# A change to a kernel

A Trainium2 kernel in raw Bass. Each change is traced through the code before it is run; then its result is given, and at the end why.

## The inputs

From the reference program:

~~~python
kernel_name = 'mk_xattn_ffn_d1_seqx_r8_af38a8'
~~~

The reference program's inputs, by name, type and shape:

~~~text
x: float32 [16, 256, 128]
ctx_1024: float32 [16, 1601, 128]
L0_xattn_q_w: float32 [128, 128]
L0_xattn_q_b: float32 [128]
L0_xattn_k_w: float32 [128, 128]
L0_xattn_k_b: float32 [128]
L0_xattn_v_w: float32 [128, 128]
L0_xattn_v_b: float32 [128]
L0_xattn_o_w: float32 [128, 128]
L0_xattn_o_b: float32 [128]
L0_ffn_router_w: float32 [8, 128]
L0_ffn_w1: float32 [8, 128, 512]
L0_ffn_w2: float32 [8, 512, 128]
~~~

## The kernel

This version passes the check below. Parts that the changes do not touch are left out, as marked.

~~~python
from contextlib import ExitStack
import numpy as np
import concourse.bass as bass
from concourse import mybir
F32 = mybir.dt.float32
F32R = mybir.dt.float32r
BF16 = mybir.dt.bfloat16
I32 = mybir.dt.int32
U32 = mybir.dt.uint32
ALU = mybir.AluOpType
ACT = mybir.ActivationFunctionType
AX = mybir.AxisListType.X
P = 128
BATCHES = 16
TOKENS = 256
CONTEXT = 1601
DIM = 128
HEADS = 16
HD = DIM // HEADS
BLOCK = 64
TILES = TOKENS // P
GROUPS = HEADS // 4
UNITS = GROUPS * TILES
EXPERTS = 8
HIDDEN = 512
ALL = BATCHES * TOKENS
CAPACITY = int(1.25 * ALL * 2 / EXPERTS) + 1
QUEUE = 1344
INIT_P = 64
INIT_R = QUEUE // INIT_P
USED = 1284
ROW = DIM + 2
# ... lines 33 to 43 left out
TAIL = USED - CAPACITY + 1
LEFT = EXPERTS * TAIL
CHUNKS = [512, 512, USED - 1024]
# ... lines 47 to 53 left out
WQ, WQR, WK, WKR, WV, WO, WR = (n * DIM for n in range(7))
WEIGHTS = WR + EXPERTS
def build(nc, x, ctx_in, weights, col_bias, row_bias, consts, consts16, q_rows, k_rows, w1, w2, out):
    scr_q = nc.dram_tensor("q_scratch", [2, MASK_ROW, HEADS * TOKENS], BF16).ap()
    scr_k = nc.dram_tensor("k_scratch", [2, FLAG_ROW, HEADS * TOKENS], BF16).ap()
    queues = nc.dram_tensor("queues", [EXPERTS * QUEUE + 4 * TOKENS, ROW], F32).ap()
# ... lines 60 to 65 left out
    with es:
        def sb(name, shape, dt=F32):
            return es.enter_context(nc.sbuf_tensor(name, shape, dt))
# ... lines 69 to 83 left out
        count = sb("count", [P, EXPERTS])
# ... lines 85 to 117 left out
        rows = two("rows", [P, 2, TILES, ROW])
        base = two("base", [P, TILES, DIM])
# ... lines 120 to 123 left out
        chosen = sb("chosen", [P, 2, TILES, EXPERTS])
        both16 = sb("both16", [P, TILES, EXPERTS], BF16)
        place = sb("place", [P, TILES, EXPERTS])
        over = sb("over", [P, TILES, EXPERTS])
        place2 = sb("place2", [P, TILES, EXPERTS])
# ... lines 129 to 135 stand in the diff
        tokf = two("tokf", [P, 11])
        same = sb("same", [P, 2, 2 * P])
        twice = sb("twice", [P, 2])
        twice_far = sb("twice_far", [P, 2])
        spare_i = sb("spare_i", [P, 11], I32)
# ... lines 141 to 158 left out
        left_work = sb("left_work", [LEFT, 12])
        left_index = sb("left_index", [LEFT, 1], I32)
        left_same = sb("left_same", [LEFT, LEFT])
        left_yT = sb("left_yT", [P, LEFT])
        left_ys = sb("left_ys", [LEFT, 2, DIM])
# ... lines 164 to 170 stand in the diff
            tags_set rowcopy_s base_s tok_s base_out0 base_out1 xn2t_mm xn2t_s logit_mm top_s exp_gate gate_s both_s prefix_mm ranked
            router indexed xs_cleared past_dve past_pool past_sp scattered0 scattered1
            xs_first xs_rest xs_in vacant_s tags_s left_in left_set left_kept left_mm left_weighed left_ready left_added w_in w_hi w_lo xt2_mm xt_hi xt_lo up_mm silu_s h_hi h_lo down_mm yt_s yt_mm ys_s said_mm found paired meet_mm met added0 added1 added2""".split():
            S[name] = sem(name)
        block = es.enter_context(nc.Block())
        def after(eng, name, per, batch, n=None):
            n = per if n is None else n
            if isinstance(batch, int):
                if batch >= BATCHES:
                    batch, n = BATCHES - 1, per
                if batch * per + n <= 0:
                    return
            eng.wait_ge(S[name], batch * per + n)
        def after_same(eng, name, per, par, pair, ahead):
            n = pair + (par + ahead) // 2
            if not isinstance(n, int) or n >= 0:
# ... lines 187 to 192 left out
        def on(batch):
            return not isinstance(batch, int) or 0 <= batch < BATCHES
        FIRST, LOOP, END, LAST = -4, 2, 10, 18
        def steps(eng, body):
            for k in range(FIRST, LOOP):
                body(k, k % 2, k // 2)
            with eng.Fori(0, (END - LOOP) // 2) as n:
                body(n * 2 + LOOP, 0, n + LOOP // 2)
                body(n * 2 + (LOOP + 1), 1, n + LOOP // 2)
# ... lines 202 to 206 left out
        def chunk_done(eng, name, per, e, c, n=None):
            n = per if n is None else n
            v = (e * NCH + c) * per + n
            if isinstance(e, int) and v <= 0:
# ... lines 211 to 218 left out
        def _(sp):
            def load_x(j, par):
# ... lines 221 to 226 left out
                sp.dma_start(xin[par][:], x[j, :, :].rearrange("(t p) c -> p t c", p=P)).then_inc(S["x_in"], 16)
            def load_context(j, par):
# ... lines 229 to 232 left out
                sp.dma_start(cin[par][:], ctx_in[j, 0:TOKENS, :].rearrange("(t p) c -> p t c", p=P)).then_inc(S["c_in"], 16)
            load_x(0, 0)
            load_context(0, 0)
            sp.dma_start(cst[:], consts).then_inc(S["consts_in"], 16)
            sp.dma_start(wts[:], weights).then_inc(S["consts_in"], 16)
            sp.dma_start(cbias[:], col_bias).then_inc(S["consts_in"], 16)
            sp.dma_start(rbias[:], row_bias.unsqueeze(0).to_broadcast([P, DIM])).then_inc(S["consts_in"], 16)
            sp.dma_start(cst16[:], consts16).then_inc(S["consts_in"], 16)
            sp.dma_start(mask_rows[MASK_ROW:P, 0, :], q_rows[MASK_ROW - FLAG_ROW:, :]).then_inc(S["masks_in"], 16)
            sp.dma_start(mask_rows[MASK_ROW:P, 1:3, :], k_rows[MASK_ROW - FLAG_ROW:, :, :]).then_inc(S["masks_in"], 16)
            load_x(1, 1)
            for n in range(2):
                sp.dma_start(scr_q[n, FLAG_ROW:MASK_ROW, :].rearrange("r (h t) -> r h t", h=HEADS),
                             q_rows[0:MASK_ROW - FLAG_ROW, :].unsqueeze(1).to_broadcast(
                                 [MASK_ROW - FLAG_ROW, HEADS, TOKENS])).then_inc(S["pack_rows_in"], 16)
                for v in range(2):
# ... lines 249 to 264 stand in the diff
                to = (scr_q, scr_k)[s][par, 0:FLAG_ROW, :].rearrange("(n d) (h t) -> (d h) n t", n=PAIRS, h=HEADS)
                if s == 0:
                    for quarter in range(4):
                        after(sp, f"packed{quarter}", 32, j - 2)
                        apart(sp, "past_sp")
                    after(sp, "part3", 1, j)
                    apart(sp, "past_sp")
                    for part, at, times in ((0, 0, 3), (1, 3, 2), (2, 5, 1)):
                        sp.dma_start(to[:, at:at + times, :],
                                     parts[:, part, 0, :].unsqueeze(1).to_broadcast([P, times, TOKENS])
# ... lines 275 to 278 left out
            def pack(j, par, quarter):
# ... lines 280 to 290 left out
                sp.dma_start(k_pack[par][0:FLAG_ROW, :, hs, :].rearrange("p v h t -> p v (h t)"),
                             scr_k[par, :, cs].unsqueeze(1).to_broadcast([FLAG_ROW, 2, 4 * TOKENS])
# ... lines 293 to 300 left out
            def body(k, par, pair):
                other = 1 - par
                if isinstance(k, int) and k == -2:
                    sp.wait_ge(S["pack_rows_in"], PACK_ROWS)
# ... lines 305 to 309 left out
                if not (isinstance(k, int) and k == FIRST):
                    if not (isinstance(k, int) and k == FIRST + 1):
# ... lines 312 to 315 left out
                if on(k - 2):
                    after(sp, "base_s", 1, k - 2)
                    sp.dma_start(out[bass.ds((k - 2) * TOKENS, TOKENS), :].rearrange("(t p) c -> p t c", p=P),
                                 base[par][:]).then_inc(S[f"base_out{par}"], 16)
                if on(k):
                    after(sp, "x1_s", 1, k - 2)
                    apart(sp, "past_sp")
                    after(sp, "xr_in", 16, k - 1)
# ... lines 324 to 331 stand in the diff
                    return
                if not isinstance(e, int) or e >= 2:
                    sp.wait_ge(S["tags_s"], (e - 1) * 2)
                    apart(sp, "past_sp")
                chunk_done(sp, "xt2_mm", 1, e - 1, 0)
                apart(sp, "past_sp")
                start = e * QUEUE
                full = queues[bass.ds(start, 10 * P), :].rearrange("(p t) c -> p t c", t=10)
                if isinstance(e, int) and e == 0:
                    sp.dma_start(xs[par][:, 0:4, :], full[:, 0:4, :]).then_inc(S["xs_first"], 16)
                    sp.dma_start(xs[par][:, 4:10, :], full[:, 4:10, :]).then_inc(S["xs_rest"], 16)
                else:
                    sp.dma_start(xs[par][:, 0:10, :], full).then_inc(S["xs_in"], 16)
                sp.dma_start(xs[par][0:USED - 10 * P, 10, :],
                             queues[bass.ds(start + 10 * P, USED - 10 * P), :]
                             ).then_inc(S["xs_rest" if isinstance(e, int) and e == 0 else "xs_in"], 16)
            def load_weights(e, par):
                if isinstance(e, int) and e >= EXPERTS:
                    return
                if not isinstance(e, int) or e >= 2:
                    sp.wait_ge(S["w_lo"], (e - 1) * 2)
                    apart(sp, "past_sp")
                if not isinstance(e, int) or e >= 1:
# ... lines 355 to 360 left out
            for n in range(2):
                sp.wait_ge(S[f"scattered{n}"], BATCHES // 2 * 2 * TILES * 16)
            load_expert(0, 0)
            for e in range(EXPERTS):
                sp.dma_start(left[TAIL * e:TAIL * (e + 1), :], queues[e * QUEUE + 10 * P:e * QUEUE + USED, DIM:DIM + 2]
                             ).then_inc(S["left_in"], 16)
            def body2(e, par):
# ... lines 368 to 375 stand in the diff
            sp.wait_ge(S["left_added"], 16)
        @block.tensor
        def _(pe):
            def mm(o, l, r, start=True, stop=True):
                return nc.tensor.matmul(o, l, r, start=start, stop=stop)
            ab, bb, cb = bank[0:2], bank[2:4], bank[4]
            m0, m1, m2 = bank[5:8]
            def readers(k, *waits):
                for name, per, batch, n in (waits if isinstance(k, int) else waits[-1:]):
# ... lines 385 to 387 left out
            def m0_read(k, n):
                readers(k, *in_turn(n, [("v_s", 1, k + 1, 1), ("norm_s", 2, k - 1, 1), ("roped_q", 2, k + 3, 2),
                                        ("ranked", 1, k - 2, 1)],
                                    [("v_s", 1, k, 1), ("norm_s", 2, k - 2, 1), ("roped_q", 2, k + 2, 2),
                                     ("ranked", 1, k - 3, 1)]))
# ... lines 393 to 402 left out
            def scores_by_query(j, par, u):
# ... lines 404 to 409 left out
                for hj in range(4):
                    for odd in range(2):
                        i, h = 2 * i2 + odd, 4 * hg + hj
                        ks = max(0, BLOCK * (i - 1))
                        last = mm(ab[u % 2][BLOCK * odd:BLOCK * odd + BLOCK, hj * P:(hj + 1) * P],
                                  q_pack[par][:, h, BLOCK * i:BLOCK * (i + 1)], k_pack[par][:, odd, h, ks:ks + P])
                last.then_inc(S["a_mm"], 1)
            def scores_by_key(j, par, u):
# ... lines 418 to 423 left out
                for hj in range(4):
                    for odd in range(2):
                        i, h = 2 * i2 + odd, 4 * hg + hj
                        ks = max(0, BLOCK * (i - 1))
                        last = mm(bb[u % 2][:, hj * P + odd * BLOCK:hj * P + (odd + 1) * BLOCK],
                                  k_pack[par][:, odd, h, ks:ks + P], q_pack[par][:, h, BLOCK * i:BLOCK * (i + 1)])
                last.then_inc(S["b_mm"], 1)
            def weigh_values(j, par, u):
# ... lines 432 to 439 left out
                for odd in range(2):
                    i = 2 * i2 + odd
                    for hj in range(4):
                        col = (hg % 2) * TOKENS + BLOCK * i
                        last = mm(cb[32 * hj:32 * hj + 32, col:col + BLOCK],
                                  v_sb[par][:, KEY_TILE[i], 4 * hg + hj, :],
                                  probs[u % 2][:, hj * P + odd * BLOCK:hj * P + (odd + 1) * BLOCK])
                last.then_inc(S["pv_mm"], 1)
            def values(k, par):
                j = k + 1
                if on(j):
                    m0_read(k, 0)
                    after(pe, "xct_s", 1, j)
                    for a in range(3):
                        last = mm(m0[:, a * P:(a + 1) * P], xcT[1 - par][:, TOKENS + BLOCK * a:TOKENS + BLOCK * a + P],
                                  wts[:, WV:WV + DIM])
                    last.then_inc(S["v_mm"], 1)
# ... lines 457 to 463 left out
            def inputs_across(k, par):
                j = k + 3
                if on(j):
                    m1_read(k, 1)
                    after(pe, "xn1_s", 2, j)
                    after(pe, "c_in", 16, j)
                    for t in range(TILES):
                        nc.tensor.transpose(m1[:, t * P:(t + 1) * P], xn1[1 - par][:, t, :], ident)
                    for t in range(TILES):
                        last = nc.tensor.transpose(m1[:, (2 + t) * P:(3 + t) * P], cin[1 - par][:, t, :], ident)
                    last.then_inc(S["xt_mm"], 1)
# ... lines 475 to 481 left out
            def context_across(k, par, t):
                j = k - 1
                if on(j):
                    (m0_read if t == 0 else m1_read)(k, 1 + t)
                    after(pe, "csb_s", 2, j)
                    for g in range(GROUPS):
                        last = nc.tensor.transpose((m0, m1)[t][:, g * P:(g + 1) * P],
                                                   csb[1 - par][:, g, t * P:(t + 1) * P], ident)
                    last.then_inc(S["ct_mm"], 1)
            def body(k, par, pair):
                if isinstance(k, int) and k == -1:
                    pe.wait_ge(S["obias_s"], 1)
                for u in range(UNITS):
# ... lines 495 to 497 left out
                    else:
                        if isinstance(k, int) and -2 <= k < 0:
                            pe.wait_ge(S["masks_made"], 3 * (k + 3))
# ... lines 501 to 506 left out
                    if u == 2:
                        if on(k - 2):
                            m2_read(k, 0)
                            after(pe, "xn2_s", 2, k - 2)
                            for t in range(TILES):
                                last = nc.tensor.transpose(m2[:, t * P:(t + 1) * P], rows[par][:, 0, t, 0:DIM], ident)
                            last.then_inc(S["xn2t_mm"], 1)
                        context_across(k, par, 0)
                        context_across(k, par, 1)
                        if on(k - 2):
                            m2_read(k, 1)
                            for t in range(TILES):
                                last = mm(m2[:, t * EXPERTS:(t + 1) * EXPERTS], xn2T[:, t * P:(t + 1) * P],
                                          wts[:, WR:WR + EXPERTS])
                            last.then_inc(S["logit_mm"], 1)
# ... lines 522 to 526 left out
                    if u == 5:
                        if on(k - 1):
                            m1_read(k, 4)
                            after(pe, "norm_s", 2, k - 1)
                            for t in range(TILES):
                                last = nc.tensor.transpose(m1[:, t * P:(t + 1) * P], ctxn[:, t, :], ident)
                            last.then_inc(S["ctxt_mm"], 1)
# ... lines 534 to 541 left out
                    if u == 6 and on(k - 1):
                        m2_read(k, 3)
                        after(pe, "ctxt_s", 1, k - 1)
                        if isinstance(k, int) and k == 1:
                            pe.wait_ge(S["bias_made"], 4)
                        mm(m2[:, 0:TOKENS], ones16[0:BIAS_ROWS, :], bias_rows[:].rearrange("p t c -> p (t c)"), True, False)
                        for t in range(TILES):
                            last = mm(m2[:, t * P:(t + 1) * P], ctxT[:, t * P:(t + 1) * P], wts[:, WO:WO + DIM], False, t == TILES - 1)
                        last.then_inc(S["y_mm"], 1)
# ... lines 551 to 554 left out
            pe.wait_ge(S["consts_in"], CONST_LOADS)
            mm(cb[:, 0:DIM], cbias[:, 4:5].to_broadcast([P, P]), wts[:, WO:WO + DIM]).then_inc(S["vbias_mm"], 1)
            steps(pe, body)
            up, downs, xt, yt = bank[0:4], (bank[4], bank[7]), bank[5], bank[6]
            def rows_across(e, par, c):
                c0 = e * NCH + c
# ... lines 561 to 571 stand in the diff
                for t, col, n in tiles_of(c):
                    last = nc.tensor.transpose(xt[:, col:col + n], xs[par][0:n, t, 0:DIM], ident[0:n, 0:n])
                last.then_inc(S["xt2_mm"], 1)
            def hidden(e, par, c, sp_):
                n = CHUNKS[c]
                chunk_done(pe, "xt_lo", 1, e, c)
                if c == 0:
                    pe.wait_ge(S["w_lo"], 2 * e + 2)
                for f in range(FC):
                    chunk_done(pe, "h_hi", FC, e, c - 1, f + 1)
                    for i, (a, b) in enumerate(((0, 0), (1, 0), (0, 1))):
                        last = mm(up[f][:, 0:n], w1p[par][:, a, f * P:(f + 1) * P], xTp[sp_][:, b, 0:n], i == 0, i == 2)
                    last.then_inc(S["up_mm"], 1)
            def out_of_hidden(e, par, c, sp_):
# ... lines 586 to 590 left out
                for f in range(FC):
                    chunk_done(pe, "h_lo", FC, e, c, f + 1)
                    for i, (a, b) in enumerate(((0, 0), (1, 0), (0, 1))):
                        last = mm(down[:, 0:n], w2p[par][:, a, f, :], hidp[sp_][:, b, f, 0:n],
                                  f == 0 and i == 0, f == FC - 1 and i == 2)
                last.then_inc(S["down_mm"], 1)
            def results_across(e, c, sp_):
# ... lines 598 to 603 left out
                if c == 2 and meets(e + 1):
                    for i in range(2):
                        mm(yt[:, (2 + i) * P:(3 + i) * P], tokf[e % 2][:, 8 + i:9 + i].to_broadcast([P, P]), ident
                           ).then_inc(S["said_mm"], 1)
                for t, col, n in full_tiles(c):
                    last = nc.tensor.transpose(yt[0:n, (col // P) * DIM:(col // P + 1) * DIM], yT[sp_][:, col:col + n], ident)
                last.then_inc(S["yt_mm"], 1)
            def meeting_rows(e):
                chunk_done(pe, "ys_s", 1, e, 0)
                for r in range(2):
                    for i in range(2):
                        last = mm(yt[:, r * P:(r + 1) * P], same[:, i, r * P:(r + 1) * P], ys[0][:, i, :], i == 0, i == 1)
                last.then_inc(S["meet_mm"], 1)
            def body2(e, par):
                first = isinstance(e, int) and e == 0
                for c in range(NCH):
# ... lines 620 to 629 left out
                    elif not first:
                        out_of_hidden(e - 1, 1 - par, NCH - 1, 1 - s)
                    if c < 2 and not first:
# ... lines 633 to 637 left out
            pe.wait_ge(S["scattered0"], BATCHES // 2 * 2 * TILES * 16)
# ... lines 639 to 647 left out
            mm(up[0][0:LEFT, 0:LEFT], left_work[:, 0:1].to_broadcast([LEFT, LEFT]), ident[0:LEFT, 0:LEFT]
# ... lines 649 to 656 left out
        def _(act):
# ... lines 658 to 677 left out
            def body(k, par, pair):
                copy_maxima(k, 1)
                exponentials(k, par, 0)
                if isinstance(k, int) and k == -1:
                    act.wait_ge(S["v_ones"], 4)
# ... lines 683 to 698 left out
                if on(k - 2):
                    after(act, "xn2_s", 2, k - 2)
                    nc.scalar.copy(rows[par][:, 1, :, 0:DIM], rows[par][:, 0, :, 0:DIM]).then_inc(S["rowcopy_s"], 1)
# ... lines 702 to 705 left out
                if on(k - 2):
                    after(act, "top_s", 1, k - 2)
                    nc.scalar.activation(rows[par][:, :, :, DIM], diff[:].unsqueeze(1).to_broadcast([P, 2, TILES]), ACT.Exp
# ... lines 709 to 725 left out
            def split_rows(e, c, s):
                if isinstance(e, int) and e >= EXPERTS:
# ... lines 728 to 731 left out
            def split_weights(e, par):
                if isinstance(e, int) and e >= EXPERTS:
# ... lines 734 to 738 left out
            def copy_results(e, c, s):
# ... lines 740 to 743 left out
                if c == NCH - 1:
                    nc.scalar.copy(left_yT[:, TAIL * e:TAIL * (e + 1)], downs[s][:, n:n + TAIL]).then_inc(S["left_kept"], 1)
            act.wait_ge(S["half_set"], 1)
# ... lines 747 to 749 left out
            def body2(e, par):
                first = isinstance(e, int) and e == 0
                for c in range(NCH):
# ... lines 753 to 769 left out
                    elif not first:
# ... lines 771 to 776 left out
        def _(dve):
# ... lines 778 to 789 left out
            def maximum_parts(j, par, half, n):
# ... lines 791 to 793 left out
                if n == 0:
                    after(dve, "max_s", UNITS, j, 4 * half + 4)
                    after(dve, "mt_mm", 2, j - 1, half + 1)
                    v.tensor_scalar(max_parts[half][:, 0, :, :], src, -1.0, None, ALU.mult).then_inc(S["mparts"], 1)
                else:
                    after(dve, "mparts", 4, j, 2 * half + 1)
                    v.scalar_tensor_tensor(max_parts[half][:, 1, :, :], src, -1.0, max_parts[half][:, 0, :, :],
                                           ALU.mult, ALU.subtract).then_inc(S["mparts"], 1)
            def norm1(k, par, n):
# ... lines 803 to 805 left out
                if n == 0:
                    after(dve, "x_in", 16, j)
# ... lines 808 to 810 left out
                elif n == 1:
# ... lines 812 to 817 left out
                elif n == 2:
                    after(dve, "mv1_s", 2, j)
                    after(dve, "rstd1_s", 1, j - 1)
                    v.tensor_scalar(var1[:], mv1[:, :, 1], EPS, None, ALU.add).then_inc(S["var1_s"], 1)
                else:
                    after(dve, "rstd1_s", 1, j)
                    after(dve, "xt_mm", 1, j - 2)
                    for t in range(TILES):
                        v.tensor_scalar(xn1[par][:, t, :], xin[par][:, t, :], mv1[:, t, 0:1], rstd1[:, t:t + 1],
                                        ALU.subtract, ALU.mult).then_inc(S["xn1_s"], 1)
            def norm2(k, par, n):
# ... lines 829 to 836 left out
                elif n == 1:
# ... lines 838 to 843 left out
                else:
                    after(dve, "mv2_s", 2, j)
                    after(dve, "rstd2_s", 1, j - 1)
                    v.tensor_scalar(var2[:], mv2[:, :, 1], EPS, None, ALU.add).then_inc(S["var2_s"], 1)
            def normalise_result(k, par, pair, t):
# ... lines 849 to 851 left out
                if t == 0:
                    after(dve, "rstd2_s", 1, j)
                    after_same(dve, "scattered", 64, par, pair, -4)
                    after_same(dve, "base_out", 16, par, pair, -4)
                v.tensor_scalar(rows[par][:, 0, t, 0:DIM], x1[par][:, t, :], mv2[:, t, 0:1], rstd2[:, t:t + 1],
                                ALU.subtract, ALU.mult).then_inc(S["xn2_s"], 1)
            def context(k):
# ... lines 859 to 868 left out
                for t in range(TILES):
                    after(dve, "rec_s", 2, j, t + 1)
                    v.tensor_tensor(ctxn[:, t, :].rearrange("p (h c) -> p h c", c=HD), sums[t][:, :, 0:HD],
                                    recip[t][:].unsqueeze(2).to_broadcast([P, HEADS, HD]), ALU.mult
                                    ).then_inc(S["norm_s"], 1)
            def rope(k, name, mms, m, which, c0, b0, i):
# ... lines 875 to 879 left out
                v.scalar_tensor_tensor((straight, turned)[i][:, which, :], m[:, i * TOKENS:(i + 1) * TOKENS],
                                       cbias[:, b0 + i:b0 + i + 1], cst[:, c0 + i * TOKENS:c0 + (i + 1) * TOKENS],
                                       ALU.add, ALU.mult).then_inc(S[name], 1)
            def route(k, par, n):
# ... lines 884 to 888 left out
                def need(count):
                    after(dve, "router", ROUTER, j, count)
# ... lines 891 to 897 left out
                elif n == 1:
# ... lines 899 to 903 left out
                elif n == 2:
# ... lines 905 to 907 left out
                    done(v.tensor_tensor(chosen[:],
                                         cst[:, EXPERT:EXPERT + 8].unsqueeze(1).unsqueeze(1).to_broadcast([P, 2, TILES, 8]),
                                         top_index[:, :, 0:2].rearrange("p t s -> p s t").unsqueeze(3).to_broadcast(
                                             [P, 2, TILES, 8]), ALU.is_equal))
                elif n == 3:
                    need(3)
                    after(dve, "prefix_mm", 1, j - 1)
                    v.tensor_tensor(both16[:], chosen[:, 0, :, :], chosen[:, 1, :, :], ALU.add).then_inc(S["both_s"], 1)
                elif n == 4:
                    after(dve, "prefix_mm", 1, j)
                    dve.wait_ge(S["counted"], 5)
                    after(dve, "ranked", 1, j - 1)
                    done(v.tensor_tensor(place[:], m0[:, 0:16].rearrange("p (t e) -> p t e", t=TILES),
                                         count[:].unsqueeze(1).to_broadcast([P, TILES, EXPERTS]), ALU.add))
                    need(4)
                    done(v.tensor_tensor(over[:], place[:], cst[:, LIMIT:LIMIT + 8].unsqueeze(1).to_broadcast(
                        [P, TILES, EXPERTS]), ALU.is_ge))
                    v.tensor_tensor(count[:], count[:], m0[:, 16:24], ALU.add).then_inc(S["ranked"], 1)
                elif n == 5:
                    need(5)
                    done(v.scalar_tensor_tensor(place2[:], over[:], FAR, place[:], ALU.mult, ALU.add))
                elif n == 6:
                    need(6)
                    done(v.tensor_tensor(picked[:], chosen[:], place2[:].unsqueeze(1).to_broadcast(
                        [P, 2, TILES, EXPERTS]), ALU.mult))
                else:
                    need(7)
                    with nc.allow_low_precision(reason="places are whole numbers below 2**24"):
# ... lines 936 to 938 left out
            def masks(n):
                if n == 0:
                    dve.wait_ge(S["masks_in"], 32)
                for dst, src in ((q_pack[n], 0), (k_pack[n][:, 0], 1), (k_pack[n][:, 1], 2)):
                    v.tensor_copy(dst[MASK_ROW:P], mask_rows[MASK_ROW:P, src, :].unsqueeze(1).to_broadcast(
                        [P - MASK_ROW, HEADS, TOKENS])).then_inc(S["masks_made"], 1)
            def start():
                dve.wait_ge(S["vbias_mm"], 1)
                v.tensor_tensor(rbias[:], rbias[:], cb[:, 0:DIM], ALU.add).then_inc(S["obias_s"], 1)
            def bias_parts(n):
                dve.wait_ge(S["obias_s"], 1)
                if n == 0:
                    v.memset(bias_rows[:], 0.0).then_inc(S["bias_made"], 1)
                    v.tensor_copy(rbias16[:, 0, :], rbias[:]).then_inc(S["bias_s"], 1)
                    dve.wait_ge(S["bias_s"], 1)
                    v.tensor_tensor(rbias_rest[:, 0, :], rbias[:], rbias16[:, 0, :], ALU.subtract).then_inc(S["bias_s"], 1)
                    dve.wait_ge(S["bias_s"], 2)
                    v.tensor_copy(rbias16[:, 1, :], rbias_rest[:, 0, :]).then_inc(S["bias_s"], 1)
                    dve.wait_ge(S["bias_s"], 3)
                    v.tensor_tensor(rbias_rest[:, 1, :], rbias_rest[:, 0, :], rbias16[:, 1, :], ALU.subtract
                                    ).then_inc(S["bias_s"], 1)
                else:
                    dve.wait_ge(S["bias_s"], 4)
                    dve.wait_ge(S["bias_made"], 1)
                    for row, src in ((0, rbias), (32, rbias_rest[:, 0, :]), (64, rbias_rest[:, 1, :])):
                        v.tensor_copy(bias_rows[row:row + 1, :, :],
                                      src[row:row + 1, :].unsqueeze(1).to_broadcast([1, TILES, DIM])
                                      ).then_inc(S["bias_made"], 1)
            def body(k, par, pair):
# ... lines 968 to 988 left out
                if isinstance(k, int) and k == FIRST:
# ... lines 990 to 992 left out
                if isinstance(k, int) and -3 <= k < -1:
                    masks(k + 3)
                if isinstance(k, int) and -1 <= k < 1:
# ... lines 996 to 1003 left out
                if on(k - 1):
# ... lines 1005 to 1007 left out
                    v.tensor_tensor(x1[other][:].rearrange("p t c -> p (t c)"),
                                    xres[other][:].rearrange("p t c -> p (t c)"), m2[:, 0:TOKENS], ALU.add
# ... lines 1010 to 1017 left out
            def rest_of_rows(e, c, s):
                if isinstance(e, int) and e >= EXPERTS:
# ... lines 1020 to 1022 left out
                                ALU.subtract).then_inc(S["xt_lo"], 1)
            def rest_of_weights(e, par):
                if isinstance(e, int) and e >= EXPERTS:
                    return
                dve.wait_ge(S["w_hi"], 2 * e + 2)
                v.tensor_tensor(w1p[par][:, 1, :], w1raw[par][:], w1p[par][:, 0, :].bitcast(F32), ALU.subtract
# ... lines 1029 to 1040 stand in the diff
                weight, tag = xs[par][:, :, DIM], xs[par][:, :, DIM + 1]
                def done(ins):
                    ins.then_inc(S["vacant_s"], 1)
                done(v.tensor_scalar(total[0][:], weight, 1.0, None, ALU.add))
                done(v.scalar_tensor_tensor(vacant[:], tag, 0.0, spare[:], ALU.is_equal, ALU.mult))
                done(v.scalar_tensor_tensor(number[:], tag, -1.0, tag, ALU.mult, ALU.max))
                done(v.scalar_tensor_tensor(share[:], tag, 0.0, weight, ALU.is_ge, ALU.max))
                dve.wait_ge(S["vacant_s"], e * 6 + 1)
                apart(dve, "past_dve")
                done(v.reciprocal(total[1][:], total[0][:]))
                dve.wait_ge(S["vacant_s"], e * 6 + 4)
                apart(dve, "past_dve")
                done(v.scalar_tensor_tensor(tokf[par][:], number[:], -1.0, vacant[:], ALU.add, ALU.add))
                dve.wait_ge(S["vacant_s"], e * 6 + 5)
                apart(dve, "past_dve")
                v.tensor_tensor(row_gate[par][:], share[:], total[1][:], ALU.mult).then_inc(S["tags_s"], 1)
                dve.wait_ge(S["vacant_s"], e * 6 + 6)
                apart(dve, "past_dve")
                v.tensor_copy(row_token[par][:], tokf[par][:]).then_inc(S["tags_s"], 1)
            def find_meetings(e, par):
# ... lines 1061 to 1071 left out
                v.tensor_tensor(twice_far[:], twice[:], spare[:, 0:2], ALU.mult).then_inc(S["paired"], 1)
# ... lines 1073 to 1078 left out
            def add_meetings(e):
                dve.wait_ge(S["meet_mm"], e - 1)
                chunk_done(dve, "ys_s", 1, e - 1, NCH - 1)
                v.tensor_tensor(ys[2][:].rearrange("p t c -> p (t c)"), ys[2][:].rearrange("p t c -> p (t c)"),
                                yt[:, 0:2 * P], ALU.add).then_inc(S["met"], 1)
            def weigh_results(e, par, c, s):
                chunk_done(dve, "yt_mm", 1, e, c)
                if isinstance(e, int) or c == 0:
                    dve.wait_ge(S["tags_s"], 2 * e + 2)
                if not isinstance(e, int) or e >= 1:
                    dve.wait_ge(S[f"added{c}"], e * (16 * len(full_tiles(c))))
                full = full_tiles(c)
                t0, m = full[0][0], len(full)
                v.tensor_tensor(ys[c][:, 0:m, :], yt[:, 0:m * DIM].rearrange("p (t c) -> p t c", c=DIM),
                                row_gate[par][:, t0:t0 + m].unsqueeze(2).to_broadcast([P, m, DIM]), ALU.mult
# ... lines 1094 to 1100 left out
            def left_tags():
                dve.wait_ge(S["left_in"], 16 * EXPERTS)
                weight, tag = left[:, 0:1], left[:, 1:2]
                step(v.scalar_tensor_tensor(number_l, tag, -1.0, tag, ALU.mult, ALU.max), 1)
                step(v.tensor_scalar(total_l, weight, 1.0, None, ALU.add), 2)
                step(v.reciprocal(recip_l, total_l), 3)
                step(v.scalar_tensor_tensor(share_l, tag, 0.0, weight, ALU.is_ge, ALU.max), 4)
                step(v.tensor_tensor(gate_l, share_l, recip_l, ALU.mult), 5)
                step(v.tensor_scalar(none_l, tag, 0.0, FAR, ALU.is_equal, ALU.mult), 6)
            def left_results():
                dve.wait_ge(S["left_mm"], 1)
                step(v.tensor_scalar(left_same[:], up0[0:LEFT, 0:LEFT], number_l, None, ALU.is_equal), 7)
                with nc.allow_low_precision(reason="counts of rows"):
                    step(v.reduce_sum(twice_l, left_same[:], AX), 8)
                step(v.tensor_scalar(twice_l, twice_l, 1.5, FAR, ALU.is_ge, ALU.mult), 9)
                step(v.scalar_tensor_tensor(far_l, left[:, 1:2], 0.0, twice_l, ALU.is_lt, ALU.mult), 10)
                step(v.tensor_tensor(far_l, far_l, none_l, ALU.max), 11)
                step(v.scalar_tensor_tensor(far_l, number_l, -1.0, far_l, ALU.add, ALU.add), 12)
                step(v.tensor_tensor(left_index[:], far_l, spare[0:LEFT, 0:1], ALU.min), 13)
                dve.wait_ge(S["left_mm"], 2)
                v.tensor_tensor(left_ys[:, 0, :], up1[0:LEFT, 0:DIM], gate_l.to_broadcast([LEFT, DIM]), ALU.mult
                                ).then_inc(S["left_weighed"], 1)
# ... lines 1123 to 1129 stand in the diff
                for c in range(NCH):
                    s = (par * NCH + c) % 2
                    for f in range(FC):
                        if f == 2:
                            if c < NCH - 1:
                                rest_of_rows(e, c + 1, 1 - s)
# ... lines 1136 to 1141 left out
                        v.tensor_tensor(hidp[s][:, 1, f, 0:CHUNKS[c]], hid[s][:, f, 0:CHUNKS[c]],
                                        hidp[s][:, 0, f, 0:CHUNKS[c]].bitcast(F32), ALU.subtract
                                        ).then_inc(S["h_lo"], 1)
                    if c < 2 and not first:
                        weigh_results(e - 1, 1 - par, c + 1, s)
                    if c == 2 and meets(e):
# ... lines 1148 to 1153 stand in the diff
                            find_meetings(e, par)
                    if first and c == 2:
                        left_tags()
            dve.wait_ge(S["spare_made"], 2)
            experts(dve, body2)
# ... lines 1159 to 1163 left out
        @block.gpsimd
        def _(pool):
            g = nc.gpsimd
            g.memset(half_neg[:], -0.5).then_inc(S["half_set"], 1)
            g.memset(empty[:], 0.0).then_inc(S["init_made"], 1)
# ... lines 1169 to 1174 stand in the diff
                    after(pool, "var1_s", 1, j)
                    after(pool, "xn1_s", 2, j - 1)
# ... lines 1177 to 1183 stand in the diff
                after(pool, "tok_s", 1, j)
# ... lines 1185 to 1192 stand in the diff
                        pool.wait_ge(S[f"scattered{1 - par}"], (BATCHES // 2 - 1) * 2 * TILES * 16)
                        between(1 - par)
            def start():
                for n in range(2):
                    g.memset(v_sb[n][:], 0.0).then_inc(S["v_ones"], 1)
                for n in range(2):
                    g.memset(xs[n][:, 10, :], 0.0).then_inc(S["xs_cleared"], 1)
                pool.wait_ge(S["v_ones"], 2)
                for n in range(2):
                    g.memset(v_sb[n][:, :, :, HD:2 * HD], 1.0).then_inc(S["v_ones"], 1)
                pool.wait_ge(S["consts_in"], CONST_LOADS)
                g.tensor_copy(count[:], cst[:, START:START + 8]).then_inc(S["counted"], 1)
                for n in range(2):
                    for choice in range(2):
                        g.tensor_scalar(nowhere[n][:, choice * TILES:(choice + 1) * TILES], cst[:, TOK:TOK + TILES], 2.0,
                                        float(EXPERTS * QUEUE + 2 * TOKENS * n + choice), ALU.mult, ALU.add
                                        ).then_inc(S["counted"], 1)
                for n in range(2):
                    for choice, sign in enumerate((1.0, -1.0)):
                        g.tensor_scalar(rows[n][:, choice, :, DIM + 1], cst[:, TOK:TOK + TILES], sign,
                                        sign * (1 + TOKENS * (n - 2)), ALU.mult, ALU.add).then_inc(S["tags_set"], 1)
# ... lines 1214 to 1216 left out
            def body(k, par, pair):
                last_steps = isinstance(k, int) and k >= BATCHES
                def base_of_output():
                    g.tensor_tensor(base[par][:], x1[par][:], rows[par][:, 0, :, 0:DIM], ALU.add).then_inc(S["base_s"], 1)
                def token_numbers(p):
                    g.tensor_tensor(rows[p][:, :, :, DIM + 1], rows[p][:, :, :, DIM + 1], tag_step[:], ALU.add
                                    ).then_inc(S["tok_s"], 1)
                if on(k - 2):
# ... lines 1225 to 1228 left out
                    if not last_steps or k == BATCHES:
                        token_numbers(par)
                if isinstance(k, int) and k == FIRST:
                    scale_of_input(k + 4)
                    start()
                if on(k + 3):
# ... lines 1235 to 1238 left out
                    g.tensor_tensor(qk[:], straight[:], turned[:], ALU.add).then_inc(S["qk_s"], 1)
# ... lines 1240 to 1250 left out
                    rows_out(k, par, token_numbers)
                else:
                    scale_of_input(k + 5)
                if last_steps and on(k - 2):
                    base_of_output()
# ... lines 1256 to 1262 stand in the diff
                    chunk_done(pool, "ys_s", 1, e, c)
                    if c == 0:
                        pool.wait_ge(S["tags_s"], 2 * e + 2)
                    if c == 0 and meets(e):
                        pool.wait_ge(S["added0"], e * (16 * len(full_tiles(0))))
                        pool.wait_ge(S["added1"], e * (16 * len(full_tiles(1))))
                        pool.wait_ge(S["paired"], 3 * (e - 1))
                    elif c == 0 and e > 0:
# ... lines 1271 to 1274 left out
                    for t, col, n in full_tiles(c):
# ... lines 1276 to 1278 left out
                        g.indirect_dma_start(out, bass.IndirectOffsetOnAxis(
                            ap=row_token[par][0:n, t:t + 1], axis=0),
                            ys[c][0:n, col // P, :], None, compute_op=ALU.add).then_inc(S[f"added{c}"], 16)
# ... lines 1282 to 1284 left out
            g.indirect_dma_start(out, bass.IndirectOffsetOnAxis(ap=left_index[:, 0:1], axis=0),
                                 left_ys[:, 1, :], None, compute_op=ALU.add).then_inc(S["left_added"], 16)
            pool.wait_ge(S["left_added"], 16)
def shape_constants():
# ... lines 1289 to 1301 left out
    c[:, LIMIT:LIMIT + 8] = e * QUEUE + CAPACITY
    c[:, START:START + 8] = e * QUEUE
# ... lines 1304 to 1321 left out
def kernel(x, ctx_1024, L0_xattn_q_w, L0_xattn_q_b, L0_xattn_k_w, L0_xattn_k_b, L0_xattn_v_w, L0_xattn_v_b,
# ... lines 1323 to 1345 left out
    out = nc.dram_tensor("out", [ALL + QUEUE, DIM], F32, kind="ExternalOutput").ap()
    build(nc, *ins, out)
    r = run_bass_kernel_spmd(nc, [arrays], core_ids=[0])
    return r.results[0]["out"][:ALL].reshape(BATCHES, TOKENS, DIM)
~~~

## The check

Each version is built for the chip and then run in the instruction-level simulator with its race detector on. The run must end, and the outputs must be finite and agree with the reference within bounds. A version can fail by a data race, a semaphore race, a deadlock, NaN or inf, wrong values, a read of memory that it has not written, or a refusal by the build. The simulator fills memory that was never written with NaN and refuses most reads of bytes that still belong to an earlier tile. The race detector takes semaphore waits and drains, with what follows from them, as order. Queue order serves between TensorE's matmuls and transposes, except in the row-tile case below; on another engine it does not order a compute instruction's write after an earlier compute instruction's read, whatever the distance. It also counts as data races, when nothing orders them, two engines on one PSUM bank and 32-partition quadrant, reads included; two matmuls from different row tiles of one tiling mode into one bank and quadrant; and two Pool instructions in which different Q7 cores both read or both write the same 16 partitions, the cores being counted from each operand's start partition. A wait on an engine's compute instruction covers its earlier compute instructions. Most reads of SBUF or PSUM bytes last written under another tensor's name are refused, padding included.

## Change 1, to the kernel above

~~~diff
--- before.py
+++ after.py
@@ -129,7 +129,11 @@
         picked = sb("picked", [P, 2, TILES, EXPERTS])
         index = two("index", [P, 2 * TILES], I32)
         mask_rows = sb("mask_rows", [P, 3, TOKENS], BF16)
-        empty = sb("empty", [INIT_P, INIT_R, ROW])
+        empty = sb("empty", [EXPERTS, TAIL, ROW])
+        slot_i = sb("slot_i", [P, EXPERTS, 10], I32)
+        slot = sb("slot", [P, EXPERTS, 10])
+        filled = sb("filled", [P, EXPERTS, 10])
+        keep = sb("keep", [P, EXPERTS, 10], I32)
         xs = two("xs", [P, 11, ROW])
         row_gate = two("row_gate", [P, 11])
         row_token = two("row_token", [P, 11], I32)
@@ -164,7 +168,7 @@
         hid = two("hid", [P, FC, 512])
         hidp = two("hidp", [P, 2, FC, 512], F32R)
         S = {}
-        for name in """consts_in masks_in pack_rows_in masks_made vbias_mm obias_s x_in c_in bias_s bias_made init_made spare_made init_out dump_out v_ones counted half_set
+        for name in """consts_in masks_in pack_rows_in masks_made vbias_mm obias_s x_in c_in bias_s bias_made init_made spare_made init_out slots_made filled_s keep_s xs_kept v_ones counted half_set
             stats1_s mv1_s var1_s rstd1_s xn1_s xt_mm xct_s q_mm k_mm roped_q roped_k qk_s part1 rest_s part2 part3
             scr_w packed0 packed1 packed2 packed3 a_mm max_s mparts mt_mm mt_s m_packed0 m_packed1 v_mm v_s b_mm prob_s pv_mm csb_s
             ct_mm rec_s norm_s ctxt_mm ctxt_s y_mm xr_in x1_s stats2_s mv2_s var2_s rstd2_s xn2_s
@@ -249,16 +253,10 @@
                     sp.dma_start(k_pack[n][FLAG_ROW:MASK_ROW, v, :, :],
                                  k_rows[0:MASK_ROW - FLAG_ROW, v, :].unsqueeze(1).to_broadcast(
                                      [MASK_ROW - FLAG_ROW, HEADS, TOKENS])).then_inc(S["pack_rows_in"], 16)
-            def empty_queues(first, last):
-                for e in range(first, last):
-                    sp.dma_start(queues[e * QUEUE:(e + 1) * QUEUE, :].rearrange("(p r) c -> p r c", p=INIT_P),
-                                 empty[:]).then_inc(S["init_out"], 16)
             load_context(1, 1)
             sp.wait_ge(S["init_made"], 1)
-            sp.dma_start(out[ALL:ALL + QUEUE, :].rearrange("(p r) c -> p r c", p=INIT_P),
-                         empty[:, :, 0:DIM]).then_inc(S["dump_out"], 16)
-            empty_queues(0, 2)
-            REST_OF_QUEUES = [(2, 4), (4, 6), (6, 7), (7, 8)]
+            tails = queues[0:EXPERTS * QUEUE, :].rearrange("(e r) c -> e r c", e=EXPERTS)[:, 10 * P:USED, :]
+            sp.dma_start(tails, empty[:]).then_inc(S["init_out"], 16)
             def parts_out(j, par, s):
                 if not on(j):
                     return
@@ -324,8 +322,6 @@
                     apart(sp, "past_sp")
                     sp.dma_start(xres[par][:], x[k, :, :].rearrange("(t p) c -> p t c", p=P)).then_inc(S["xr_in"], 16)
                 pack(k + 2, par, 2)
-                if isinstance(k, int) and -2 <= k < LOOP:
-                    empty_queues(*REST_OF_QUEUES[k + 2])
             steps(sp, body)
             def load_expert(e, par):
                 if isinstance(e, int) and e >= EXPERTS:
@@ -368,8 +364,7 @@
                 load_weights(e + 1, 1 - par)
                 load_expert(e + 1, 1 - par)
             experts(sp, body2)
-            sp.wait_ge(S["init_out"], 16 * EXPERTS)
-            sp.wait_ge(S["dump_out"], 16)
+            sp.wait_ge(S["init_out"], 16)
             for n in range(2):
                 sp.wait_ge(S[f"base_out{n}"], 16 * BATCHES // 2)
             added_all(sp, EXPERTS)
@@ -561,11 +556,11 @@
                 if c == 0:
                     if isinstance(e, int) and e >= EXPERTS:
                         return
-                    if isinstance(e, int) and e == 0:
-                        pe.wait_ge(S["xs_first"], 16)
-                    else:
+                    pe.wait_ge(S["xs_kept"], e + 2 if e else 1)
+                    if e:
                         pe.wait_ge(S["xs_in"], e * 32)
                 if isinstance(e, int) and e == 0 and c == 1:
+                    pe.wait_ge(S["xs_kept"], 2)
                     pe.wait_ge(S["xs_rest"], 32)
                 chunk_done(pe, "xt_hi", 1, e, c - 1)
                 chunk_done(pe, "xt_lo", 1, e, c - 1)
@@ -1029,12 +1024,28 @@
                                 ).then_inc(S["w_lo"], 1)
                 v.tensor_tensor(w2p[par][:, 1, :, :], w2raw[par][:], w2p[par][:, 0, :, :].bitcast(F32), ALU.subtract
                                 ).then_inc(S["w_lo"], 1)
-            def tags(e, par):
-                if isinstance(e, int) and e == 0:
+            def places():
+                after(dve, "ranked", 1, BATCHES - 1)
+                dve.wait_ge(S["slots_made"], 2)
+                v.tensor_tensor(filled[:], slot[:], count[:].unsqueeze(2).to_broadcast([P, EXPERTS, 10]), ALU.is_lt
+                                ).then_inc(S["filled_s"], 1)
+                dve.wait_ge(S["filled_s"], 1)
+                v.tensor_scalar(keep[:], filled[:], -1.0, None, ALU.mult).then_inc(S["keep_s"], 1)
+            def keep_rows(e, par, t0=0, t1=10):
+                if e >= EXPERTS:
+                    return
+                if e == 0 and t0 == 0:
+                    dve.wait_ge(S["keep_s"], 1)
                     dve.wait_ge(S["xs_first"], 16)
+                elif e == 0:
                     dve.wait_ge(S["xs_rest"], 32)
                 else:
                     dve.wait_ge(S["xs_in"], e * 32)
+                xi = xs[par][:, t0:t1, :].bitcast(I32)
+                v.tensor_tensor(xi, xi, keep[:, e, t0:t1].unsqueeze(2).to_broadcast([P, t1 - t0, ROW]), ALU.bitwise_and
+                                ).then_inc(S["xs_kept"], 1)
+            def tags(e, par):
+                dve.wait_ge(S["xs_kept"], e + 2)
                 if not isinstance(e, int) or e > 0:
                     added_all(dve, e - 1)
                 apart(dve, "past_dve")
@@ -1123,7 +1134,10 @@
                 dve.wait_ge(S["left_mm"], 3)
                 v.tensor_copy(left_ys[:, 1, :], up2[0:LEFT, 0:DIM]).then_inc(S["left_ready"], 1)
             up0, up1, up2 = bank[0:3]
+            places()
             rest_of_weights(0, 0)
+            keep_rows(0, 0, 0, 4)
+            keep_rows(0, 0, 4, 10)
             rest_of_rows(0, 0, 0)
             def body2(e, par):
                 first = isinstance(e, int) and e == 0
@@ -1148,6 +1162,7 @@
                         add_meetings(e)
                     if c == 0:
                         rest_of_weights(e + 1, 1 - par)
+                        keep_rows(e + 1, 1 - par)
                     if c == 1:
                         tags(e, par)
                         if meets(e):
@@ -1169,6 +1184,10 @@
             g.iota(spare_i[:], pattern=[[1, 11]], base=ALL + 1, channel_multiplier=10).then_inc(S["spare_made"], 1)
             pool.wait_ge(S["spare_made"], 1)
             g.tensor_copy(spare[:], spare_i[:]).then_inc(S["spare_made"], 1)
+            g.iota(slot_i[:].rearrange("p e t -> p (e t)"), pattern=[[QUEUE, EXPERTS], [1, 10]], base=0,
+                   channel_multiplier=10).then_inc(S["slots_made"], 1)
+            pool.wait_ge(S["slots_made"], 1)
+            g.tensor_copy(slot[:], slot_i[:]).then_inc(S["slots_made"], 1)
             pool.wait_ge(S["half_set"], 1)
             def scale_of_input(j):
                 if on(j):
@@ -1177,7 +1196,7 @@
                     g.tensor_tensor(rstd1[:], var1[:], half_neg[:], ALU.pow).then_inc(S["rstd1_s"], 1)
             def rows_out(k, par, between):
                 j = k - 2
-                pool.wait_ge(S["init_out"], 16 * EXPERTS)
+                pool.wait_ge(S["init_out"], 16)
                 after(pool, "gate_s", 1, j)
                 after(pool, "exp_gate", 1, j)
                 after(pool, "rowcopy_s", 1, j)
@@ -1185,8 +1204,7 @@
                 apart(pool, "past_pool")
                 for n in range(2 * TILES):
                     g.indirect_dma_start(queues, bass.IndirectOffsetOnAxis(ap=index[par][:, n:n + 1], axis=0),
-                                         rows[par][:, n // TILES, n % TILES, :], None, compute_op=ALU.add
-                                         ).then_inc(S[f"scattered{par}"], 16)
+                                         rows[par][:, n // TILES, n % TILES, :], None).then_inc(S[f"scattered{par}"], 16)
                     if n == 2:
                         scale_of_input(k + 5)
                     if n == 1 and isinstance(k, int) and k == BATCHES:
@@ -1256,7 +1274,6 @@
             steps(pool, body)
             for n in range(2):
                 pool.wait_ge(S[f"base_out{n}"], 16 * BATCHES // 2)
-            pool.wait_ge(S["dump_out"], 16)
             def body2(e, par):
                 for c in range(NCH):
                     s = (par * NCH + c) % 2
~~~

### Trace

1. The hunks in order.
   - SBUF: `empty` becomes `[EXPERTS, TAIL, ROW]`. New are `slot_i`, `slot`, `filled` and `keep`, all `[P, 8, 10]`.
   - Semaphores: `dump_out` goes. `slots_made`, `filled_s`, `keep_s` and `xs_kept` come.
   - SP: `empty_queues` and the zeroing of `out[ALL:ALL+QUEUE]` go. One DMA zeroes `tails`. The end wait on `init_out` becomes 16.
   - PE: `rows_across` waits on `xs_kept`.
   - DVE: `places` and `keep_rows` are added, and `tags` waits on `xs_kept`.
   - Pool: iota and copy of slot numbers; `init_out` wait 16; the scatter into `queues` loses `compute_op=ALU.add`; the `dump_out` wait goes.

2. Constants. CAPACITY = int(1.25·4096·2/8)+1 = 1281. TAIL = 1284−1281+1 = 4, and LEFT = 32. `tails` takes rows 1280..1283 of each 1344-row queue, shape [8, 4, 130], which equals `empty`. Space: `empty` falls from 21·130·4 = 10920 to 2080 bytes per partition, and the new tensors add 4·320 = 1280. SBUF shrinks.

3. Is the tail DMA ordered before the scatters? SP waits `init_made` ≥ 1, the memset of `empty`. Pool waits `init_out` ≥ 16 in `rows_out`, the full increment of the single DMA. A plain write to row 1280 therefore lands after the zeroing. Closed.

4. Slot numbers. The iota pattern `[[QUEUE, 8], [1, 10]]` with multiplier 10 gives e·1344 + t + 10p. The load uses `"(p t) c -> p t c", t=10`, so partition p, tile t holds row 10p+t. They match. The values stay below 10752, exact in fp32. Pool waits `slots_made` ≥ 1 before its copy, and DVE waits ≥ 2.

5. Does `count` hold the end of each queue? It starts at e·QUEUE and `ranked` adds `m0[:, 16:24]` per batch. `after(dve, "ranked", 1, 15)` waits for 16, so the last update has completed. `filled = slot < count` is right if places start at e·QUEUE; the prefix matrix lies in lines left out. An overfull expert keeps all 1280 slots, which agrees with LIMIT.

6. Mask values. 1.0·−1.0 becomes int32 −1, and 0·−1 becomes 0. The AND runs on `bitcast(I32)` operands. The Trainium skill's page on DVE scalar operands and raw-bit mode states that AND passes raw bits exactly on the 32-bit lane. A NaN pattern ANDed with 0 becomes +0.0. The shapes [P, t1−t0, 130] agree, and both inputs start at partition 0.

7. `xs_kept` counts. Two increments come for e = 0 (tiles 0..3, then 4..9), then one per expert: 2, 3, 4 and so on. PE for e = 0 waits 1, then 2 at chunk 1. For e = 1 it waits 3, for e = 7 it waits 9. Total 9. `tags(e)` waits e+2: 2 at e = 0, 9 at e = 7. One engine makes every increment, so no other increment can meet a wait. `keep_rows(8)` returns at once. `if e` needs a Python integer; the body of `experts` is left out, though Pool's `e > 0` and PE's `tokf[e % 2]` use e the same way.

8. Does `keep_rows(e + 1)` at c == 0 deadlock? It waits `xs_in` ≥ (e+1)·32. SP issues that load after `tags_s` ≥ 2e, met in DVE body e−1, and after `xt2_mm` of (e, 0). PE reaches that with `xs_kept` ≥ e+2, given in DVE body e−1, or before the loop for e = 0. The preceding `rest_of_weights(e + 1)` already needs SP's earlier `load_weights(e + 1)`. No cycle shows in the printed lines.

9. Buffer reuse. For e = 2, the load into `xs[0]` waits `tags_s` ≥ 2, later on DVE than `keep_rows(0)`, and `xt2_mm` of (1, 0), later on PE than all transposes of expert 0. Tile 10 is not masked; its four loaded partitions come from the zeroed tail. DVE's earlier wait on `xs_rest` ≥ 32 or `xs_in` covers the read in `tags`. Closed.

10. The scatter as a plain write. A filled place receives one row from one choice, so adding is not needed. Within a batch the dropped rows have distinct `nowhere` numbers, 2·token + choice.

11. Which bytes does `load_expert` read, and who wrote them? Before, `empty_queues` wrote all 1344 rows of every queue. Now only rows 1280..1283 and the scattered rows are written. There are at most 4096·2 = 8192 choices for 8·1280 = 10240 slots, so at least 2048−8 slots of `queues` stay unwritten on any input. `sp.dma_start(xs[par][:, 0:10, :], full)` reads all 1280 rows of each expert, and for e = 0 the two split loads do the same. That is a DMA read of DRAM that the kernel never wrote, filled with NaN. The AND of step 6 hides the values later, but does not undo the read.

12. Which rows does the output add touch? A vacant slot has tag 0, so `vacant` = `spare` = ALL+1+10p+t, and `tokf` = ALL+10p+t. The row is `out[4096 + 10p + t]`. `indirect_dma_start(out, ..., compute_op=ALU.add)` reads it before writing; the skill's DMA page says that an accumulate reads its destination and writes it later. The removed `dump_out` DMA was the printed writer of these rows. With about 2048 vacant slots, the read reaches bytes the kernel never wrote, unless output buffers arrive initialised, which no line shows. Even then step 11 stands. `[:ALL]` drops these rows from the result, so the returned values would not suffer.

13. Weighing. Ordering, counts, masks and shapes close. If a DMA may carry unwritten bytes through, the masked values are right and the kernel passes; that is the main doubt. Under the stated check, a read of memory that was never written fails, and step 11 makes such a read certain on every schedule, first met at `load_expert(0, 0)`. The dump-row accumulates come later. The forecast is a refusal for reading unwritten memory.

Verdict before the run: it reads memory that it has not written, or goes out of bounds (chance of passing: 42 in 100).

### Result

The version produced NaN or inf.

~~~text
NonfiniteError: queues has 21840 nan elements, 32.8125%
~~~

## Why change 1 failed

Another version passed the same check. Against the failing version (the hunks that bear on the fault; 6 others are left out):

~~~diff
--- before.py
+++ after.py
@@ -129,11 +129,7 @@
         picked = sb("picked", [P, 2, TILES, EXPERTS])
         index = two("index", [P, 2 * TILES], I32)
         mask_rows = sb("mask_rows", [P, 3, TOKENS], BF16)
-        empty = sb("empty", [EXPERTS, TAIL, ROW])
-        slot_i = sb("slot_i", [P, EXPERTS, 10], I32)
-        slot = sb("slot", [P, EXPERTS, 10])
-        filled = sb("filled", [P, EXPERTS, 10])
-        keep = sb("keep", [P, EXPERTS, 10], I32)
+        empty = sb("empty", [INIT_P, INIT_R, ROW])
         xs = two("xs", [P, 11, ROW])
         row_gate = two("row_gate", [P, 11])
         row_token = two("row_token", [P, 11], I32)
@@ -253,10 +249,14 @@
                     sp.dma_start(k_pack[n][FLAG_ROW:MASK_ROW, v, :, :],
                                  k_rows[0:MASK_ROW - FLAG_ROW, v, :].unsqueeze(1).to_broadcast(
                                      [MASK_ROW - FLAG_ROW, HEADS, TOKENS])).then_inc(S["pack_rows_in"], 16)
+            def empty_queues(first, last):
+                for e in range(first, last):
+                    sp.dma_start(queues[e * QUEUE:(e + 1) * QUEUE, :].rearrange("(p r) c -> p r c", p=INIT_P),
+                                 empty[:]).then_inc(S["init_out"], 16)
             load_context(1, 1)
             sp.wait_ge(S["init_made"], 1)
-            tails = queues[0:EXPERTS * QUEUE, :].rearrange("(e r) c -> e r c", e=EXPERTS)[:, 10 * P:USED, :]
-            sp.dma_start(tails, empty[:]).then_inc(S["init_out"], 16)
+            empty_queues(0, 2)
+            REST_OF_QUEUES = [(2, 4), (4, 6), (6, 7), (7, 8)]
             def parts_out(j, par, s):
                 if not on(j):
                     return
@@ -322,6 +322,8 @@
                     apart(sp, "past_sp")
                     sp.dma_start(xres[par][:], x[k, :, :].rearrange("(t p) c -> p t c", p=P)).then_inc(S["xr_in"], 16)
                 pack(k + 2, par, 2)
+                if isinstance(k, int) and -2 <= k < LOOP:
+                    empty_queues(*REST_OF_QUEUES[k + 2])
             steps(sp, body)
             def load_expert(e, par):
                 if isinstance(e, int) and e >= EXPERTS:
@@ -364,7 +366,7 @@
                 load_weights(e + 1, 1 - par)
                 load_expert(e + 1, 1 - par)
             experts(sp, body2)
-            sp.wait_ge(S["init_out"], 16)
+            sp.wait_ge(S["init_out"], 16 * EXPERTS)
             for n in range(2):
                 sp.wait_ge(S[f"base_out{n}"], 16 * BATCHES // 2)
             added_all(sp, EXPERTS)
@@ -1196,7 +1174,7 @@
                     g.tensor_tensor(rstd1[:], var1[:], half_neg[:], ALU.pow).then_inc(S["rstd1_s"], 1)
             def rows_out(k, par, between):
                 j = k - 2
-                pool.wait_ge(S["init_out"], 16)
+                pool.wait_ge(S["init_out"], 16 * EXPERTS)
                 after(pool, "gate_s", 1, j)
                 after(pool, "exp_gate", 1, j)
                 after(pool, "rowcopy_s", 1, j)
~~~

The change stops zeroing most of `queues`. Its one DMA into `tails` zeroes rows 1280 to 1283 of each queue, and the scatters fill only the places taken. `sp.dma_start(xs[par][:, 0:4, :], full[:, 0:4, :])` then reads vacant rows as well.

The message fits this first load. 21840 / 0.328125 = 66560 = 128·4·130, the size of that source. 21840 / 130 = 168 rows = 42 partitions of 4. Partitions 86 to 127 of expert 0 were therefore vacant, so its queue likely held 854 to 860 rows. The NaN is the simulator's fill, met at the DMA source before `ALU.bitwise_and` in `keep_rows` could clear it.

The rule comes from the stated check together with the message: unwritten memory holds NaN, and the DMA's source must be finite.

The repair restores `empty` at `[INIT_P, INIT_R, ROW]`, `empty_queues`, `REST_OF_QUEUES` and the waits on `16 * EXPERTS`. Every row read now has a writer that finishes before the scatters, so the unwritten read is gone and not merely hidden. The plain scatter stays.

On a chip (not run) only the checker's objection would remain. Leftover bits would be loaded, and the skill's page on raw-bit mode says AND is exact on the 32-bit lane, so a mask of 0 gives zeros before PE or `tags` reads them.

The trace in hindsight. Step 11 decided it: `load_expert` reads slots of `queues` that nothing wrote, first at `load_expert(0, 0)`. The cause was right, but step 13's "a refusal for reading unwritten memory" is false in form: the message is a `NonfiniteError` on `queues`. Step 11's "at least 2048−8" is a needlessly loose bound: 10240 − 8192 = 2048. Recounted and correct are 10920, 2080 and 1280 bytes, the 9 `xs_kept` increments, and row 4096+10p+t.

The result settles step 13's doubt: masking after the load does not satisfy the check. Step 12's second suspicion, the lost `dump_out` zeroing, is also in the passing version, so the check does not object to it. Steps 5 and 7 leaned on left-out lines, the prefix matrix and `experts`, and said so.

To carry over. When a change drops the zeroing of a DRAM buffer and masks the values after loading, count the rows each load reads against the rows written. A mask applied in SBUF comes too late for a check on the DMA's source.
